# A change to a kernel

A Trainium2 kernel in Tile. Each change is traced through the code before it is run; then its result is given, and at the end why.

## The kernel

This version passes the check below. Parts that the changes do not touch are left out, as marked.

~~~python
from contextlib import ExitStack
import concourse.bass as bass
import concourse.tile as tile
from concourse import mybir
from concourse.masks import make_identity
from concourse._compat import with_exitstack
F32 = mybir.dt.float32
I32 = mybir.dt.int32
AF = mybir.ActivationFunctionType
ALU = mybir.AluOpType
AX = mybir.AxisListType
PSUM = bass.MemoryType.PSUM
DRAM = bass.MemoryType.DRAM
P = 128
NB = 4
NC = 4
NS = 16
CN = NC * NS
CH = 10
KCONV = 4
SL = CH + 1
TW = 20
TM = TW + 1
NE = 8
CAPACITY = int(1.5 * 4 * 512 * 2 / NE)
S_CW, S_CB, S_BDT, S_D, S_NW, S_AL, S_RS = 0, 16, 20, 24, 28, 30, 94
S_ALL = 95
@with_exitstack
def mamba_then_moe(ctx, tc, x, w_in, w_dt, w_bc, w_out, small, w_r, w1, b1, w2, b2, out, capacity=CAPACITY):
    nc = tc.nc
    B, L, DM = x.shape
    KM = DM // P
    G = B // NB
    NTOK = B * L
    NT = NTOK // P
    HF = w1.shape[2]
    NH = HF // P
    NSLOT = NE * capacity
    dram = ctx.enter_context(tc.tile_pool(name="dram", bufs=1, space=DRAM))
    x1_d = dram.tile([NTOK, DM], F32, tag="x1_d", name="x1_d")
    lg_d = dram.tile([NTOK, NE], F32, tag="lg_d", name="lg_d")
    ein_d = dram.tile([NSLOT, DM], F32, tag="ein_d", name="ein_d")
    eo_d = dram.tile([NSLOT, DM], F32, tag="eo_d", name="eo_d")
    const = ctx.enter_context(tc.tile_pool(name="const", bufs=1))
    ident = const.tile([P, P], F32, tag="ident", name="ident")
    make_identity(nc, ident)
    ones = const.tile([P, P], F32, tag="ones", name="ones")
    nc.gpsimd.memset(ones, 1.0)
    tri = const.tile([P, P], F32, tag="tri", name="tri")
    nc.gpsimd.memset(tri, 1.0)
# ... lines 51 to 54 left out
    desc = const.tile([P, NE], F32, tag="desc", name="desc")
    for e in range(NE):
        nc.gpsimd.memset(desc[:, e : e + 1], float(NE - e))
    eps_ln = const.tile([P, 1], F32, tag="eps_ln", name="eps_ln")
    nc.gpsimd.memset(eps_ln, 1e-5)
    gates = const.tile([P, 2, NT], F32, tag="gates", name="gates")
    slot_g = const.tile([P, 2, NT], I32, tag="slot_g", name="slot_g")
    carry = const.tile([P, NE], F32, tag="carry", name="carry")
    nc.gpsimd.memset(carry, 0.0)
    ps_mm = ctx.enter_context(tc.tile_pool(name="ps_mm", bufs=2, space=PSUM))
    def routing(g, route, rows):
        N = NT // 2
        t0 = g * N
        lg = route.tile([P, N, NE], F32, tag="lg", name=f"lg_{g}")
# ... lines 69 to 71 left out
        def wide(v):
            return v.unsqueeze(2).to_broadcast([P, N, NE])
        descb = desc.unsqueeze(1).to_broadcast([P, N, NE])
        def small_tile(tag):
            return route.tile([P, N], F32, tag=tag, name=f"{tag}_{g}")
        def big_tile(tag):
            return route.tile([P, N, NE], F32, tag=tag, name=f"{tag}_{g}")
# ... lines 79 to 106 left out
        within = ps_mm.tile([P, 512], F32, tag="mm", name=f"within_{g}")
        total = ps_mm.tile([P, 512], F32, tag="mm", name=f"total_{g}")
        nc.tensor.matmul(within[:, : N * NE], tri, flat, start=True, stop=True)
        nc.tensor.matmul(total[:, : N * NE], ones, flat, start=True, stop=True)
        tot = route.tile([P, NE, N], F32, tag="tot", name=f"tot_{g}")
# ... lines 112 to 115 left out
        keep_on = route.tile([P, NE, N], F32, tag="keep_on", name=f"keep_on_{g}")
        nc.vector.memset(keep_on, 1.0)
        nc.vector.memset(keep_on[:, :, 0:1], 0.0)
        incl = route.tile([P, NE, N], F32, tag="incl", name=f"incl_{g}")
# ... lines 120 to 137 left out
        slot_s = route.tile([P, 2, N], I32, tag="slot_s", name=f"slot_s_{g}")
# ... lines 139 to 157 left out
        for i in range(N):
            row = rows.tile([P, DM], F32, tag="row", name=f"row_{g}_{i}")
# ... lines 160 to 169 left out
    with ExitStack() as mctx:
        wpool = mctx.enter_context(tc.tile_pool(name="wpool", bufs=1))
        big = mctx.enter_context(tc.tile_pool(name="big", bufs=1))
        pU = mctx.enter_context(tc.tile_pool(name="pU", bufs=4))
        p1 = mctx.enter_context(tc.tile_pool(name="p1", bufs=1))
        p2 = mctx.enter_context(tc.tile_pool(name="p2", bufs=2))
        dbc = mctx.enter_context(tc.tile_pool(name="dbc", bufs=3, space=DRAM))
        ps_u = mctx.enter_context(tc.tile_pool(name="ps_u", bufs=1, space=PSUM))
        ps_b = mctx.enter_context(tc.tile_pool(name="ps_b", bufs=1, space=PSUM))
        ps_y = mctx.enter_context(tc.tile_pool(name="ps_y", bufs=1, space=PSUM))
        ps_n = mctx.enter_context(tc.tile_pool(name="ps_n", bufs=1, space=PSUM))
        zero = p2.tile([P, DM], F32, tag="v", name="zero")
# ... lines 182 to 190 left out
        sm = wpool.tile([P, S_ALL], F32, tag="sm", name="sm")
        nc.sync.dma_start(out=sm, in_=small)
        w_in_sb = wpool.tile([P, KM, 2 * NC * P], F32, tag="w_in", name="w_in_sb")
        nc.sync.dma_start(out=w_in_sb, in_=w_in.rearrange("(k p) o -> p k o", p=P))
        w_dt_sb = wpool.tile([P, NC, NC * P], F32, tag="w_dt", name="w_dt_sb")
        nc.sync.dma_start(out=w_dt_sb, in_=w_dt.rearrange("(k p) o -> p k o", p=P))
        w_bc_sb = wpool.tile([P, NC, 48], F32, tag="w_bc", name="w_bc_sb")
        nc.sync.dma_start(out=w_bc_sb, in_=w_bc.rearrange("(k p) o -> p k o", p=P))
        w_out_sb = wpool.tile([P, NC, DM], F32, tag="w_out", name="w_out_sb")
        nc.sync.dma_start(out=w_out_sb, in_=w_out.rearrange("(k p) o -> p k o", p=P))
        w_r_sb = wpool.tile([P, KM, NE], F32, tag="w_r", name="w_r_sb")
        nc.sync.dma_start(out=w_r_sb, in_=w_r.rearrange("(k p) o -> p k o", p=P))
        brow = wpool.tile([P, P], F32, tag="brow", name="brow")
        nc.gpsimd.memset(brow, 0.0)
        nc.sync.dma_start(
            out=brow[:NC, :], in_=small[:, S_CB : S_CB + NC].rearrange("p o -> o p")
        )
        hd = wpool.tile([P, NC], F32, tag="hd", name="hd")
        def column(value, tag):
            t = wpool.tile([P, 1], F32, tag=tag, name=tag)
            nc.gpsimd.memset(t, value)
            return t
        r_dt = (0.1 - 0.001) / 2.0
        c_dt = (0.1 + 0.001) / 2.0
        k_dt = 0.5 / (r_dt + 1e-8)
        b_tanh = column(-c_dt * k_dt, "b_tanh")
        b_one = column(1.0, "b_one")
        mhalf = wpool.tile([P, NB], F32, tag="mhalf", name="mhalf")
        nc.gpsimd.memset(mhalf, -0.5)
        bound = wpool.tile([P, P], F32, tag="bound", name="bound")
        nc.gpsimd.memset(bound, 1.0 / 400.0)
        a16 = wpool.tile([P, CN], F32, tag="a16", name="a16")
        nc.scalar.activation(a16, sm[:, S_AL : S_AL + CN], AF.Tanh, scale=0.5 / (5.0 + 1e-8))
        nc.scalar.activation(a16, a16, AF.Exp, scale=10.0)
        nc.vector.tensor_scalar(a16, a16, -0.5 / (8.0 + 1e-8), None, ALU.mult)
        scl = wpool.tile([P, 1], F32, tag="scl", name="scl")
        nc.vector.tensor_scalar(scl, sm[:, S_RS : S_RS + 1], -1.0, 80.0, ALU.mult, ALU.min)
        nc.scalar.activation(scl, scl, AF.Exp)
        nc.vector.tensor_scalar(scl, scl, 1.0, None, ALU.add)
        nc.vector.reciprocal(scl, scl)
        nc.vector.tensor_scalar(scl, scl, 0.125, None, ALU.mult)
        nc.vector.tensor_scalar(hd, sm[:, S_D : S_D + NC], 0.5, None, ALU.mult)
        nc.vector.tensor_scalar(w_dt_sb, w_dt_sb, 0.5, None, ALU.mult)
        nc.vector.tensor_scalar(w_bc_sb[:, :, 0:32], w_bc_sb[:, :, 0:32], 0.25, None, ALU.mult)
        nc.vector.tensor_scalar(w_bc_sb[:, :, 32:48], w_bc_sb[:, :, 32:48], 0.5, None, ALU.mult)
        taps = wpool.tile([P, NC * KCONV, P], F32, tag="taps", name="taps")
        for i in range(NC * KCONV):
            nc.vector.tensor_scalar(taps[:, i, :], ident, sm[:, S_CW + i : S_CW + i + 1], None, ALU.mult)
        NDA = 8
        dAs = []
        for i in range(NDA):
            d = big.tile([P, NS * NB, SL], F32, tag=f"dA{i}", name=f"dA{i}")
# ... lines 243 to 245 left out
        for i in range(2):
            t = wpool.tile([48, TW // CH, G, NB, SL], F32, tag=f"cst{i}", name=f"cst{i}")
            nc.vector.memset(t, 1.0)
            cst.append(t)
        windows = [(tb, min(TM, L - tb), min(TW, L - tb)) for tb in range(0, L, TW)]
        NW = len(windows)
        QW = TW // CH * G * NC
        todo = []
        def at(time, what, *args):
            todo.append((time, len(todo), what, args))
        def view(t, n, T):
            return t[:, : n * B * T].rearrange("p (c t b) -> p c t b", c=n, b=B)
        W = [dict() for _ in windows]
        units = {}
        def mm(name):
            return ps_mm.tile([P, 512], F32, tag="mm", name=name)
        hist = (KCONV - 1) * B
        HR = B * TM // 2
        def load(w):
            tb, T, ny = windows[w]
            R = B * T // 2
            W[w]["xt"] = xt = p2.tile([HR, 2, DM], F32, tag="xt", name=f"xt_{w}")
            xw = x[:, tb : tb + T, :].rearrange("b t d -> t b d")
            for i in range(2):
                fetch(xt, xw, R, i)
# ... lines 271 to 285 left out
        def rms(w, step):
            r = W[w]
            R = B * windows[w][1] // 2
            if step == 0:
                r["xn"] = p2.tile([HR, 2, DM], F32, tag="xn", name=f"xn_{w}", bufs=1)
                r["ss"] = p2.tile([P, 2], F32, tag="ss", name=f"ss_{w}")
# ... lines 292 to 305 left out
        def turn(w):
            r = W[w]
            S = B * windows[w][1]
            R = S // 2
            r["ptr"] = ptr = mm(f"ptr_{w}")
            for i in range(2):
                for k in range(KM):
                    nc.tensor.transpose(
                        ptr[:, k * S + i * R : k * S + (i + 1) * R],
                        r["xn"][:R, i, k * P : (k + 1) * P], ident[:R, :R],
                    )
        def turned(w):
            r = W[w]
            S = B * windows[w][1]
            r["xnT"] = xnT = p2.tile([P, KM * B * TM], F32, tag="xnT", name=f"xnT_{w}")
            for k in range(KM):
                nc.scalar.activation(
                    xnT[:, k * S : (k + 1) * S], r["ptr"][:, k * S : (k + 1) * S], AF.Copy,
                    scale=sm[:, S_NW + k : S_NW + k + 1],
                )
        def project(w, half):
            r = W[w]
            S = B * windows[w][1]
# ... lines 329 to 338 left out
        def branch(w, half):
            r = W[w]
            S = B * windows[w][1]
            if half == 0:
                r["xb"] = xb = p1.tile([P, NC, hist + TM * B], F32, tag="xb", name=f"xb_{w}")
# ... lines 344 to 351 left out
            if half == 1 and w + 1 < NW:
                r["xh"] = p2.tile([P, NC, hist], F32, tag="xh", name=f"xh_{w}")
                nc.gpsimd.tensor_copy(r["xh"], r["xb"][:, :, TW * B : TW * B + hist])
        def gate(w, half, step):
            r = W[w]
            S = B * windows[w][1]
            if half == 0 and step == 0:
                r["sg"] = p2.tile([P, NC * B * TM], F32, tag="sg", name=f"sg_{w}")
            cut = r["sg"][:, half * 2 * S : (half + 1) * 2 * S]
            pp = r["pp", 2 + half]
            if step == 0:
                nc.scalar.activation(cut, pp[:, : 2 * S], AF.Tanh, scale=0.5)
            else:
                nc.vector.scalar_tensor_tensor(cut, cut, 1.0, pp[:, : 2 * S], ALU.add, ALU.mult)
        def convolve(w, c):
            r = W[w]
            S = B * windows[w][1]
# ... lines 369 to 379 left out
        def convolved(w, half, step):
            r = W[w]
            S = B * windows[w][1]
            if half == 0 and step == 0:
                r["xc"] = p1.tile([P, NC * B * TM], F32, tag="xc", name=f"xc_{w}")
            cut = r["xc"][:, half * 2 * S : (half + 1) * 2 * S]
            pc = r["pc", half]
            if step == 0:
                nc.scalar.activation(cut, pc[:, : 2 * S], AF.Tanh, scale=0.5)
            else:
                nc.vector.scalar_tensor_tensor(cut, cut, 1.0, pc[:, : 2 * S], ALU.add, ALU.mult)
        def find_bc(w):
            r = W[w]
            S = B * windows[w][1]
            r["pb"] = pb = mm(f"pb_{w}")
            for k in range(NC):
                nc.tensor.matmul(
                    pb[:48, :S], w_bc_sb[:, k, :], r["xc"][:, k * S : (k + 1) * S],
                    start=(k == 0), stop=(k == NC - 1),
                )
        def spread_bc(w):
            tb, T, ny = windows[w]
            r = W[w]
            S = B * T
# ... lines 404 to 406 left out
            r["b_d"] = dbc.tile([TW // CH, G, NS, NB, CH], F32, tag="b_d", name=f"b_d_{w}")
            r["c_d"] = dbc.tile([TW // CH, G, NS, NB, SL], F32, tag="c_d", name=f"c_d_{w}")
# ... lines 409 to 415 left out
            for j in range(nch):
                for g in range(G):
                    nc.sync.dma_start(
                        out=r["b_d"][j, g], in_=cs[:NS, j, g, :, :CH]
                    )
                    nc.sync.dma_start(
# ... lines 422 to 424 left out
            if w == 0:
                b0 = p1.tile([NS, B], F32, tag="b0", name="b0")
                nc.scalar.copy(b0, r["pb"][:NS, :B])
                b0_d = dbc.tile([NS, B], F32, tag="b0_d", name="b0_d")
                nc.sync.dma_start(out=b0_d, in_=b0)
                r["b0"] = p1.tile([P, NS, B], F32, tag="b0b", name="b0b")
# ... lines 431 to 434 left out
        def skip_of(w, c):
            r = W[w]
            S = B * windows[w][1]
            if c == 0:
                r["dx"] = p2.tile([P, NC * B * TM], F32, tag="dx", name=f"dx_{w}")
            nc.gpsimd.tensor_scalar(
                r["dx"][:, c * S : (c + 1) * S], r["xc"][:, c * S : (c + 1) * S],
                hd[:, c : c + 1], None, ALU.mult,
            )
        def find_dt(w, c):
            r = W[w]
            S = B * windows[w][1]
            if c % 2 == 0:
                r["pd"] = mm(f"pd_{w}_{c}")
            for k in range(NC):
                nc.tensor.matmul(
                    r["pd"][:, c % 2 * S : (c % 2 + 1) * S],
                    w_dt_sb[:, k, c * P : (c + 1) * P],
                    r["xc"][:, k * S : (k + 1) * S],
                    start=(k == 0), stop=(k == NC - 1),
                )
        def clip_dt(w, half):
            r = W[w]
            S = B * windows[w][1]
            if half == 0:
                r["sp"] = p1.tile([P, NC * B * TM], F32, tag="sp", name=f"sp_{w}")
            for i in range(2):
                c = 2 * half + i
                nc.vector.tensor_scalar(
                    r["sp"][:, c * S : (c + 1) * S], r["pd"][:, i * S : (i + 1) * S],
                    sm[:, S_BDT + c : S_BDT + c + 1], 30.0, ALU.add, ALU.min,
                )
        def softplus(w):
            sp = W[w]["sp"][:, : NC * B * windows[w][1]]
            nc.scalar.activation(sp, sp, AF.Exp)
            nc.scalar.activation(sp, sp, AF.Ln, bias=b_one)
            r = W[w]
            T = windows[w][1]
            r["dt"] = p1.tile([P, NC * B * TM], F32, tag="dt", name=f"dt_{w}")
            nc.scalar.activation(
                by_sequence(r["dt"], T), view(sp, NC, T).rearrange("p c t b -> p c b t"), AF.Tanh,
                scale=k_dt, bias=b_tanh,
            )
        def by_sequence(t, T):
            return t[:, : NC * B * T].rearrange("p (c b t) -> p c b t", c=NC, b=B)
        def finish_dt(w):
            dt = W[w]["dt"][:, : NC * B * windows[w][1]]
            nc.vector.tensor_scalar(dt, dt, 2.0 * r_dt, c_dt, ALU.mult, ALU.add)
        def weigh_x(w):
            r = W[w]
            T = windows[w][1]
            r["dtx"] = p2.tile([P, NC * B * TM], F32, tag="dtx", name=f"dtx_{w}")
            for c in range(NC):
                nc.gpsimd.tensor_tensor(
                    by_sequence(r["dtx"], T)[:, c],
                    by_sequence(r["dt"], T)[:, c],
                    view(r["xc"], NC, T)[:, c].rearrange("p t b -> p b t"),
                    ALU.mult,
                )
        NTH = 5
        n_th = 0
        def tanhs(w, c, n0, n1):
            nonlocal n_th
            tb, T, ny = windows[w]
            n = min(TW, T - 1)
            r = W[w]
            if n0 == 0:
                r["th", c] = big.tile(
                    [P, NS, B * TW], F32, tag=f"th{n_th % NTH}", name=f"th_{w}_{c}"
                )
                n_th += 1
            dtv = by_sequence(r["dt"], T)
            for i in range(n0, n1):
                cn = c * NS + i
                nc.scalar.activation(
                    r["th", c][:, i, : B * n].rearrange("p (b t) -> p b t", b=B),
                    dtv[:, c, :, 1 : 1 + n], AF.Tanh, scale=a16[:, cn : cn + 1],
                )
        class Unit:
            pass
        def first_states():
            r = W[0]
            dtxv = by_sequence(r["dtx"], windows[0][1])
            for g in range(G):
                v = units[g, -1]
                v.U = pU.tile([P, CN, NB, SL], F32, tag="U", name=f"U_{g}_first")
                v.h_last = v.U[:, :, :, CH]
                seqs = slice(g * NB, (g + 1) * NB)
                for c in range(NC):
                    nc.gpsimd.tensor_tensor(
                        v.h_last[:, c * NS : (c + 1) * NS, :],
                        dtxv[:, c, seqs, 0].unsqueeze(1).to_broadcast([P, NS, NB]),
                        r["b0"][:, :, seqs],
                        ALU.mult,
                    )
                v.nm, v.slot = f"{g}_first", 2 * NB * g
                for step in range(4):
                    norm(v, step)
        norms = ps_n.tile([P, 512], F32, tag="norms", name="norms")
        def norm(v, step):
            if step == 0:
                v.sq = p2.tile([P, NB, CN], F32, tag="sq", name=f"sq_{v.nm}", bufs=1)
                nc.gpsimd.tensor_tensor(
                    v.sq.rearrange("p b x -> p x b"), v.h_last, v.h_last, ALU.mult
                )
            elif step == 1:
                v.part = p2.tile([P, NB], F32, tag="part", name=f"part_{v.nm}")
                nc.vector.tensor_reduce(v.part, v.sq, AX.X, ALU.add)
            elif step == 2:
                v.total = norms[:, v.slot : v.slot + NB]
                nc.tensor.matmul(v.total, bound, v.part, start=True, stop=True)
            elif step == 3:
                v.f = p2.tile([P, NB], F32, tag="f", name=f"f_{v.nm}")
                nc.vector.tensor_scalar(v.f, v.total, 1e-18, None, ALU.add)
                nc.gpsimd.tensor_tensor(v.f, v.f, mhalf, ALU.pow)
            else:
                v.pn = norms[:, v.slot + NB : v.slot + 2 * NB]
                nc.tensor.matmul(v.pn, ident, v.f, start=True, stop=True)
        n_dA = 0
        def expand(v, c):
            nonlocal n_dA
            dA = dAs[n_dA % NDA]
            n_dA += 1
            v.dA[c] = dA
            w, g, su = v.w, v.g, v.su
            if su < CH:
                nc.gpsimd.memset(dA[:, :, 1 + su :], 0.0)
            n = min(TW, windows[w][1] - 1)
            th = W[w]["th", c][:, :, : B * n].rearrange("p n (b t) -> p n b t", b=B)
            nc.scalar.activation(
                dA.rearrange("p (n b) t -> p n b t", b=NB)[:, :, :, 1 : 1 + su],
                th[:, :, g * NB : (g + 1) * NB, v.t0 : v.t0 + su], AF.Exp, scale=16.0,
            )
        def need_b(v):
            v.bb = p2.tile([P, NS * NB * CH], F32, tag="bb", name=f"bb_{v.nm}")
            nc.sync.dma_start(
                out=v.bb,
                in_=W[v.w]["b_d"][v.j, v.g].rearrange("n b t -> (n b t)").partition_broadcast(P),
            )
        def place_b(v):
            pb = ps_b.tile([P, 1024], F32, tag="pbc", name=f"pbc_{v.nm}")
            lo = 512 - NS * NB * CH // 2
            v.pb = pb[:, lo : lo + NS * NB * CH]
            nc.scalar.copy(v.pb, v.bb)
        def scan(v, c):
            if c == 0:
                v.U = pU.tile([P, CN, NB, SL], F32, tag="U", name=f"U_{v.nm}")
                v.h_last = v.U[:, :, :, CH]
            ut = ps_u.tile([P, 1024], F32, tag="u", name=f"u_{v.nm}_{c}")
            lo = 512 - NS * NB * SL // 2
            u = ut[:, lo : lo + NS * NB * SL]
            uv = u.rearrange("p (n b t) -> p n b t", b=NB, t=SL)
            su = v.su
            if su < CH:
                nc.vector.memset(uv[:, :, :, 1 + su :].rearrange("p n b t -> p (n b) t"), 0.0)
            dtx = by_sequence(W[v.w]["dtx"], windows[v.w][1])[
                :, c, v.g * NB : (v.g + 1) * NB, v.t0 + 1 : v.t0 + 1 + su
            ]
            nc.vector.tensor_tensor(
                uv[:, :, :, 1 : 1 + su],
                dtx.unsqueeze(1).to_broadcast([P, NS, NB, su]),
                v.pb.rearrange("p (n b t) -> p n b t", b=NB, t=CH)[:, :, :, :su],
                ALU.mult,
            )
            p = v.before
            nc.vector.scalar_tensor_tensor(
                uv[:, :, :, 0],
                p.pn.unsqueeze(1).to_broadcast([P, NS, NB]), 1.0,
                p.h_last[:, c * NS : (c + 1) * NS, :], ALU.min, ALU.mult,
            )
            nc.vector.tensor_tensor_scan(
                v.U[:, c * NS : (c + 1) * NS].rearrange("p x b t -> p (x b t)"),
                v.dA[c].rearrange("p x t -> p (x t)"), u, 0.0, ALU.mult, ALU.add,
            )
        def need_c(v):
            v.cb = p2.tile([P, NS * NB * SL], F32, tag="cb", name=f"cb_{v.nm}")
            nc.sync.dma_start(
                out=v.cb,
                in_=W[v.w]["c_d"][v.j, v.g].rearrange("n b t -> (n b t)").partition_broadcast(P),
            )
        def times_c(v, c):
            cut = v.U[:, c * NS : (c + 1) * NS].rearrange("p x b t -> p (x b t)")
            nc.gpsimd.tensor_tensor(cut, cut, v.cb, ALU.mult)
        def sum_rest(v, n0, n1):
            ty = v.ty
            if n0 == 0:
                py = ps_y.tile([P, 512], F32, tag="py", name=f"py_{v.nm}")
                v.py = py[:, : NC * NB * ty].rearrange("p (c b t) -> p c b t", c=NC, b=NB)
            Uc = v.U.rearrange("p (c n) b t -> p c n b t", n=NS)
            for n in range(n0, n1):
                nc.tensor.matmul(
                    v.py, ident, Uc[:, :, n, :, 0:ty], start=(n == 0), stop=False
                )
        def sum_last(v):
            ty = v.ty
            r = W[v.w]
            dxv = view(r["dx"], NC, windows[v.w][1]).rearrange("p c t b -> p c b t")
            dxv = dxv[:, :, v.g * NB : (v.g + 1) * NB, v.t0 : v.t0 + ty]
            nc.tensor.matmul(v.py, ident, dxv, start=False, stop=True)
        def gated(v):
            sgv = view(W[v.w]["sg"], NC, windows[v.w][1])
            sgv = sgv[:, :, v.t0 : v.t0 + v.ty, v.g * NB : (v.g + 1) * NB]
            nc.vector.tensor_tensor(sgv, sgv, v.py.rearrange("p c b t -> p c t b"), ALU.mult)
        def load_again(w):
            tb, T, ny = windows[w]
            W[w]["v"] = v = p2.tile([HR, 2, DM], F32, tag="v", name=f"v_{w}")
            xw = x[:, tb : tb + ny, :].rearrange("b t d -> t b d")
            for i in range(2):
                fetch(v, xw, B * ny // 2, i)
        def leave(w, step):
            tb, T, ny = windows[w]
            S = B * T
            r = W[w]
            R = B * ny // 2
# ... lines 649 to 658 left out
            elif step == 1:
# ... lines 660 to 663 left out
                st = p2.tile([P, 2, 6], F32, tag="st", name=f"st_{w}")
                r["mv"] = mv = p2.tile([P, 2, 2], F32, tag="mv", name=f"mv_{w}")
# ... lines 666 to 669 left out
            elif step == 2:
                r["rs"] = rs = p2.tile([P, 2], F32, tag="rs", name=f"rs_{w}")
                r["mr"] = mr = p2.tile([P, 2], F32, tag="mr", name=f"mr_{w}")
# ... lines 673 to 697 left out
            elif step == 5:
                r["vT"] = vT = p2.tile([P, 2 * KM * HR], F32, tag="vT", name=f"vT_{w}", bufs=1)
                nc.scalar.copy(vT[:, : 2 * KM * R], r["pt"][:, : 2 * KM * R])
            elif step == 6:
                r["pl"] = pl = mm(f"pl_{w}")
                for i in range(2):
                    for k in range(KM):
                        nc.tensor.matmul(
                            pl[:R, i * NE : (i + 1) * NE],
                            r["vT"][:, (i * KM + k) * R : (i * KM + k + 1) * R], w_r_sb[:, k, :],
                            start=(k == 0), stop=(k == KM - 1),
                        )
            else:
                lgt = p2.tile([P, 2, NE], F32, tag="lgt", name=f"lgt_{w}")
                nc.scalar.copy(lgt[:R].rearrange("p i e -> p (i e)"), r["pl"][:R, : 2 * NE])
                n = ny // 2
                for i in range(2):
# ... lines 715 to 718 left out
        for w, (tb, T, ny) in enumerate(windows):
            t = w * QW
            nch = (ny + CH - 1) // CH
            at(t - 40, load, w)
            for i, d in enumerate((-31.7, -30.9, -28.2)):
                at(t + d, rms, w, i)
            at(t - 27.4, turn, w)
            at(t - 26.5, turned, w)
            at(t - 26.2, project, w, 0)
            at(t - 25.4, branch, w, 0)
            at(t - 25.2, project, w, 1)
            at(t - 24.4, branch, w, 1)
            for c, d in enumerate((-23.2, -22.2, -21.2, -20.2)):
                at(t + d, convolve, w, c)
            at(t - 21.5, convolved, w, 0, 0)
            at(t - 20.9, convolved, w, 0, 1)
            at(t - 19.5, convolved, w, 1, 0)
            at(t - 18.9, convolved, w, 1, 1)
            at(t - 18.8, find_bc, w)
            at(t - 17.8, spread_bc, w)
            for c, d in enumerate((-17.8, -16.8, -15.8, -14.9)):
                at(t + d, find_dt, w, c)
            at(t - 15.9, clip_dt, w, 0)
            at(t - 14.4, clip_dt, w, 1)
            for c in range(NC):
                at(t - 8.5 + 0.9 * c, skip_of, w, c)
            at(t - 14.3, softplus, w)
            at(t - 12.6, finish_dt, w)
            at(t - 12.3, weigh_x, w)
            if w == 0:
                at(t - 12.0, first_states)
            starts = [-12.5, -7.8, -5.6, -3.3]
            ends = [-7.8, -5.6, -3.3, -1.1]
            for c in range(NC):
                for i in range(0, NS, 2):
                    at(t + starts[c] + (ends[c] - starts[c]) * i / NS, tanhs, w, c, i, i + 2)
            at(t + 2.4, project, w, 2)
            at(t + 3.5, gate, w, 0, 0)
            at(t + 4.1, gate, w, 0, 1)
            at(t + 3.6, project, w, 3)
            at(t + 4.5, gate, w, 1, 0)
            at(t + 5.1, gate, w, 1, 1)
            at(t + 18, load_again, w)
            for step, d in enumerate((24.4, 25.9, 26.3, 27.3, 28.2, 28.8, 29.6, 30.2)):
                at(t + d, leave, w, step)
            for j in range(nch):
                for g in range(G):
                    v = Unit()
                    v.w, v.j, v.g, v.nm = w, j, g, f"{g}_{w}_{j}"
                    v.t0 = j * CH
                    v.ty, v.su = min(CH, ny - v.t0), min(CH, T - 1 - v.t0)
                    v.dA = {}
                    last = tb + v.t0 + v.ty == L
                    n = w * (TW // CH) + j
                    v.slot = 2 * NB * (G * ((n + 1) % 2) + g)
                    units[g, n] = v
                    q = t + NC * (G * j + g)
                    def start(v=v, n=n):
                        v.before = units[v.g, n - 1]
                    at(q - 5.0, need_b, v)
                    at(q - 0.35, place_b, v)
                    at(q - 0.05, start)
                    at(q + 1.5, need_c, v)
                    for c in range(NC):
                        at(q + c - 3.9, expand, v, c)
                        at(q + c, scan, v, c)
                        at(q + c + 4.2, times_c, v, c)
                    if not last:
                        for step, d in enumerate((4.1, 4.7, 4.95, 5.7, 7.5)):
                            at(q + d, norm, v, step)
                    for i in range(4):
                        at(q + 8.6 + i, sum_rest, v, i * NS // 4, (i + 1) * NS // 4)
                    at(q + 11.75, sum_last, v)
                    at(q + 12.2, gated, v)
        with tc.manual_schedule():
            for g in range(G):
                units[g, -1] = Unit()
                at(NC * g - 0.5, norm, units[g, -1], 4)
            todo.sort(key=lambda e: (e[0], e[1]))
            for _, _, what, args in todo:
                what(*args)
    with ExitStack() as rctx:
        route = rctx.enter_context(tc.tile_pool(name="route", bufs=2))
        rows = rctx.enter_context(tc.tile_pool(name="rows", bufs=4))
# ... lines 803 to 805 left out
    NSB = blk // P
    with ExitStack() as ectx:
        wp = ectx.enter_context(tc.tile_pool(name="ew", bufs=2))
        hp = ectx.enter_context(tc.tile_pool(name="eh", bufs=2))
        ps_e = ectx.enter_context(tc.tile_pool(name="ps_e", bufs=4, space=PSUM))
        b1s = hp.tile([P, NE * NH], F32, tag="b1s", name="b1s", bufs=1)
        nc.sync.dma_start(out=b1s, in_=b1)
        for e in range(NE):
            w1s = wp.tile([P, KM, HF], F32, tag="w1s", name=f"w1s_{e}")
            nc.sync.dma_start(out=w1s, in_=w1[e].rearrange("(k p) h -> p k h", p=P))
            w2s = wp.tile([P, NH, DM], F32, tag="w2s", name=f"w2s_{e}")
            nc.scalar.dma_start(out=w2s, in_=w2[e].rearrange("(k p) o -> p k o", p=P))
            b2s = wp.tile([P, DM], F32, tag="b2s", name=f"b2s_{e}")
            nc.sync.dma_start(out=b2s, in_=b2[e].partition_broadcast(P))
            for t in range(capacity // blk):
                nm = f"{e}_{t}"
                at = e * capacity + t * blk
                xe = hp.tile([P, NSB, DM], F32, tag="xe", name=f"xe_{nm}", bufs=3)
# ... lines 824 to 826 left out
                xeT = hp.tile([P, KM, blk], F32, tag="xeT", name=f"xeT_{nm}")
                for k in range(KM):
                    pt = ps_mm.tile([P, 512], F32, tag="mm", name=f"ept_{nm}_{k}")
# ... lines 830 to 834 left out
                hT = hp.tile([P, NH, blk], F32, tag="hT", name=f"hT_{nm}")
                for c in range(NH):
                    ph = ps_e.tile([P, 512], F32, tag="ph", name=f"ph_{nm}_{c}")
# ... lines 838 to 847 left out
                oe = hp.tile([P, NSB, DM], F32, tag="oe", name=f"oe_{nm}")
                for s in range(NSB):
                    po = ps_mm.tile([P, 512], F32, tag="mm", name=f"epo_{nm}_{s}")
# ... lines 851 to 859 left out
    with tc.tile_pool(name="comb", bufs=4) as cp:
        for i in range(NT):
            row = cp.tile([P, DM], F32, tag="row1", name=f"row1_{i}")
            nc.sync.dma_start(out=row, in_=x1_d[i * P : (i + 1) * P, :])
            for k in range(2):
                got = cp.tile([P, DM], F32, tag=f"got{k}", name=f"got{k}_{i}")
# ... lines 866 to 876 left out
            st = cp.tile([P, 6], F32, tag="st2", name=f"st2_{i}")
            nc.vector.bn_stats(st, row)
            mv = cp.tile([P, 2], F32, tag="mv2", name=f"mv2_{i}")
            nc.vector.bn_aggr(mv, st)
            rs = cp.tile([P, 1], F32, tag="rs2", name=f"rs2_{i}")
# ... lines 882 to 887 left out
    def chunks(v, n):
        v = np.asarray(v)
        return v.reshape(n, P, -1).transpose(1, 0, 2).reshape(P, -1)
# ... lines 891 to 921 left out
def build(arrays, capacity=CAPACITY):
    import concourse.bacc as bacc
    nc = bacc.Bacc("TRN2", target_bir_lowering=False, num_devices=1)
    args = [
        nc.dram_tensor(f"in_{k}", a.shape, mybir.dt.from_np(a.dtype), kind="ExternalInput").ap()
        for k, a in arrays.items()
    ]
    B, L, DM = arrays["x"].shape
    out = nc.dram_tensor("out_y", (B * L, DM), F32, kind="ExternalOutput").ap()
    with tile.TileContext(nc) as tc:
        mamba_then_moe(tc, *args, out, capacity=capacity)
    return nc
def kernel(**inputs):
    import numpy as np
    from concourse.bass_utils import run_bass_kernel_spmd
    arrays = {k: np.ascontiguousarray(v) for k, v in laid_out(inputs).items()}
    nc = build(arrays)
    r = run_bass_kernel_spmd(nc, [{f"in_{k}": a for k, a in arrays.items()}], core_ids=[0])
    return r.results[0]["out_y"].reshape(arrays["x"].shape)
~~~

## The check

Each version is built for the chip and then run in the instruction-level simulator with its race detector on. The run must end, and the outputs must be finite and agree with the reference within bounds. A version can fail by a data race, a semaphore race, a deadlock, NaN or inf, wrong values, a read of memory that it has not written, or a refusal by the build. The simulator fills memory that was never written with NaN and refuses most reads of bytes that still belong to an earlier tile. Tile gives a tile its slot at its first write; tiles of one tag take their slots in the order in which the code first writes them, while other ready work may be reordered; a deadlock over slots is found when the kernel is built.

## Change 1, to the kernel above

~~~diff
--- before.py
+++ after.py
@@ -25,6 +25,36 @@
 CAPACITY = int(1.5 * 4 * 512 * 2 / NE)
 S_CW, S_CB, S_BDT, S_D, S_NW, S_AL, S_RS = 0, 16, 20, 24, 28, 30, 94
 S_ALL = 95
+WHEN = {
+    "load": (-40,),
+    "rms": (-31.7, -30.9, -28.2),
+    "turn": (-27.4,),
+    "turned": (-26.5,),
+    "project": (-26.2, -25.2, 2.4, 3.6),
+    "branch": (-25.4, -24.4),
+    "convolve": (-23.2, -22.2, -21.2, -20.2),
+    "convolved": (-21.5, -20.9, -19.5, -18.9),
+    "find_bc": (-18.8,),
+    "spread_bc": (-17.8,),
+    "find_dt": (-17.8, -16.8, -15.8, -14.9),
+    "clip_dt": (-15.9, -14.4),
+    "skip_of": (-8.5, -7.6, -6.7, -5.8),
+    "softplus": (-14.3,),
+    "weigh_x": (-12.3,),
+    "place_dtx": (-3.0, 1.0),
+    "tanhs": (-12.5, -7.8, -5.6, -3.3, -1.1),
+    "gate": (3.5, 4.1, 4.5, 5.1),
+    "load_again": (18,),
+    "leave": (24.4, 25.9, 26.3, 27.3, 28.2, 28.8, 29.6, 30.2),
+    "need_b": -4.5,
+    "need_c": 1.5,
+    "expand": -3.9,
+    "times_c": 4.2,
+    "norm": (4.1, 4.6, 4.99, 5.19, 7.5),
+    "sum_rest": (8.6, 9.6, 10.6, 11.6),
+    "sum_last": 11.75,
+    "gated": 12.2,
+}
 @with_exitstack
 def mamba_then_moe(ctx, tc, x, w_in, w_dt, w_bc, w_out, small, w_r, w1, b1, w2, b2, out, capacity=CAPACITY):
     nc = tc.nc
@@ -223,6 +253,12 @@
         nc.scalar.activation(a16, sm[:, S_AL : S_AL + CN], AF.Tanh, scale=0.5 / (5.0 + 1e-8))
         nc.scalar.activation(a16, a16, AF.Exp, scale=10.0)
         nc.vector.tensor_scalar(a16, a16, -0.5 / (8.0 + 1e-8), None, ALU.mult)
+        a_dt = wpool.tile([P, CN], F32, tag="a_dt", name="a_dt")
+        nc.vector.tensor_scalar(a_dt, a16, 2.0 * r_dt, None, ALU.mult)
+        a_c = wpool.tile([P, CN], F32, tag="a_c", name="a_c")
+        nc.vector.tensor_scalar(a_c, a16, c_dt, None, ALU.mult)
+        cap = wpool.tile([P, NC], F32, tag="cap", name="cap")
+        nc.vector.tensor_scalar(cap, sm[:, S_BDT : S_BDT + NC], -1.0, 30.0, ALU.mult, ALU.add)
         scl = wpool.tile([P, 1], F32, tag="scl", name="scl")
         nc.vector.tensor_scalar(scl, sm[:, S_RS : S_RS + 1], -1.0, 80.0, ALU.mult, ALU.min)
         nc.scalar.activation(scl, scl, AF.Exp)
@@ -231,7 +267,7 @@
         nc.vector.tensor_scalar(scl, scl, 0.125, None, ALU.mult)
         nc.vector.tensor_scalar(hd, sm[:, S_D : S_D + NC], 0.5, None, ALU.mult)
         nc.vector.tensor_scalar(w_dt_sb, w_dt_sb, 0.5, None, ALU.mult)
-        nc.vector.tensor_scalar(w_bc_sb[:, :, 0:32], w_bc_sb[:, :, 0:32], 0.25, None, ALU.mult)
+        nc.vector.tensor_scalar(w_bc_sb[:, :, 0:32], w_bc_sb[:, :, 0:32], 0.5 * r_dt, None, ALU.mult)
         nc.vector.tensor_scalar(w_bc_sb[:, :, 32:48], w_bc_sb[:, :, 32:48], 0.5, None, ALU.mult)
         taps = wpool.tile([P, NC * KCONV, P], F32, tag="taps", name="taps")
         for i in range(NC * KCONV):
@@ -437,8 +473,10 @@
             S = B * windows[w][1]
             if c == 0:
                 r["dx"] = p2.tile([P, NC * B * TM], F32, tag="dx", name=f"dx_{w}")
+            T = windows[w][1]
             nc.gpsimd.tensor_scalar(
-                r["dx"][:, c * S : (c + 1) * S], r["xc"][:, c * S : (c + 1) * S],
+                by_sequence(r["dx"], T)[:, c],
+                view(r["xc"], NC, T)[:, c].rearrange("p t b -> p b t"),
                 hd[:, c : c + 1], None, ALU.mult,
             )
         def find_dt(w, c):
@@ -458,15 +496,17 @@
             S = B * windows[w][1]
             if half == 0:
                 r["sp"] = p1.tile([P, NC * B * TM], F32, tag="sp", name=f"sp_{w}")
-            for i in range(2):
-                c = 2 * half + i
-                nc.vector.tensor_scalar(
-                    r["sp"][:, c * S : (c + 1) * S], r["pd"][:, i * S : (i + 1) * S],
-                    sm[:, S_BDT + c : S_BDT + c + 1], 30.0, ALU.add, ALU.min,
-                )
+            nc.vector.tensor_tensor(
+                r["sp"][:, 2 * half * S : 2 * (half + 1) * S].rearrange("p (c x) -> p c x", c=2),
+                r["pd"][:, : 2 * S].rearrange("p (c x) -> p c x", c=2),
+                cap[:, 2 * half : 2 * half + 2].unsqueeze(2).to_broadcast([P, 2, S]), ALU.min,
+            )
         def softplus(w):
             sp = W[w]["sp"][:, : NC * B * windows[w][1]]
-            nc.scalar.activation(sp, sp, AF.Exp)
+            S = B * windows[w][1]
+            for c in range(NC):
+                cut = sp[:, c * S : (c + 1) * S]
+                nc.scalar.activation(cut, cut, AF.Exp, bias=sm[:, S_BDT + c : S_BDT + c + 1])
             nc.scalar.activation(sp, sp, AF.Ln, bias=b_one)
             r = W[w]
             T = windows[w][1]
@@ -477,19 +517,16 @@
             )
         def by_sequence(t, T):
             return t[:, : NC * B * T].rearrange("p (c b t) -> p c b t", c=NC, b=B)
-        def finish_dt(w):
-            dt = W[w]["dt"][:, : NC * B * windows[w][1]]
-            nc.vector.tensor_scalar(dt, dt, 2.0 * r_dt, c_dt, ALU.mult, ALU.add)
         def weigh_x(w):
             r = W[w]
             T = windows[w][1]
-            r["dtx"] = p2.tile([P, NC * B * TM], F32, tag="dtx", name=f"dtx_{w}")
+            r["dtx"] = p2.tile([P, NC * B * TM], F32, tag="dtx", name=f"dtx_{w}", bufs=1)
             for c in range(NC):
-                nc.gpsimd.tensor_tensor(
+                nc.gpsimd.scalar_tensor_tensor(
                     by_sequence(r["dtx"], T)[:, c],
-                    by_sequence(r["dt"], T)[:, c],
+                    by_sequence(r["dt"], T)[:, c], 0.5 * c_dt / r_dt,
                     view(r["xc"], NC, T)[:, c].rearrange("p t b -> p b t"),
-                    ALU.mult,
+                    ALU.add, ALU.mult,
                 )
         NTH = 5
         n_th = 0
@@ -508,7 +545,8 @@
                 cn = c * NS + i
                 nc.scalar.activation(
                     r["th", c][:, i, : B * n].rearrange("p (b t) -> p b t", b=B),
-                    dtv[:, c, :, 1 : 1 + n], AF.Tanh, scale=a16[:, cn : cn + 1],
+                    dtv[:, c, :, 1 : 1 + n], AF.Tanh,
+                    scale=a_dt[:, cn : cn + 1], bias=a_c[:, cn : cn + 1],
                 )
         class Unit:
             pass
@@ -527,29 +565,32 @@
                         r["b0"][:, :, seqs],
                         ALU.mult,
                     )
-                v.nm, v.slot = f"{g}_first", 2 * NB * g
+                v.nm = f"{g}_first"
                 for step in range(4):
                     norm(v, step)
-        norms = ps_n.tile([P, 512], F32, tag="norms", name="norms")
         def norm(v, step):
             if step == 0:
-                v.sq = p2.tile([P, NB, CN], F32, tag="sq", name=f"sq_{v.nm}", bufs=1)
-                nc.gpsimd.tensor_tensor(
-                    v.sq.rearrange("p b x -> p x b"), v.h_last, v.h_last, ALU.mult
-                )
+                v.sq = p2.tile([P, CN, NB], F32, tag="sq", name=f"sq_{v.nm}", bufs=1)
+                nc.gpsimd.tensor_tensor(v.sq, v.h_last, v.h_last, ALU.mult)
             elif step == 1:
-                v.part = p2.tile([P, NB], F32, tag="part", name=f"part_{v.nm}")
-                nc.vector.tensor_reduce(v.part, v.sq, AX.X, ALU.add)
+                v.total = ps_n.tile([P, 512], F32, tag="total", name=f"total_{v.nm}")
+                for c in range(NC):
+                    nc.tensor.matmul(
+                        v.total[:, : NS * NB], bound,
+                        v.sq[:, c * NS : (c + 1) * NS].rearrange("p n b -> p (n b)"),
+                        start=(c == 0), stop=(c == NC - 1),
+                    )
             elif step == 2:
-                v.total = norms[:, v.slot : v.slot + NB]
-                nc.tensor.matmul(v.total, bound, v.part, start=True, stop=True)
+                v.f = p2.tile([P, NB], F32, tag="f", name=f"f_{v.nm}")
+                nc.vector.tensor_reduce(
+                    v.f, v.total[:, : NS * NB].rearrange("p (n b) -> p b n", b=NB), AX.X, ALU.add
+                )
             elif step == 3:
-                v.f = p2.tile([P, NB], F32, tag="f", name=f"f_{v.nm}")
-                nc.vector.tensor_scalar(v.f, v.total, 1e-18, None, ALU.add)
+                nc.gpsimd.tensor_scalar(v.f, v.f, 1e-18, None, ALU.add)
                 nc.gpsimd.tensor_tensor(v.f, v.f, mhalf, ALU.pow)
             else:
-                v.pn = norms[:, v.slot + NB : v.slot + 2 * NB]
-                nc.tensor.matmul(v.pn, ident, v.f, start=True, stop=True)
+                v.pf = W[v.next_w]["pdt", v.g][:, NC * NB * TM : NC * NB * TM + NB]
+                nc.scalar.copy(v.pf, v.f)
         n_dA = 0
         def expand(v, c):
             nonlocal n_dA
@@ -571,11 +612,13 @@
                 out=v.bb,
                 in_=W[v.w]["b_d"][v.j, v.g].rearrange("n b t -> (n b t)").partition_broadcast(P),
             )
-        def place_b(v):
-            pb = ps_b.tile([P, 1024], F32, tag="pbc", name=f"pbc_{v.nm}")
-            lo = 512 - NS * NB * CH // 2
-            v.pb = pb[:, lo : lo + NS * NB * CH]
-            nc.scalar.copy(v.pb, v.bb)
+        def place_dtx(w, g):
+            T = windows[w][1]
+            W[w]["pdt", g] = pdt = ps_b.tile([P, 512], F32, tag=f"pdt{g}", name=f"pdt_{w}_{g}")
+            nc.scalar.copy(
+                pdt[:, : NC * NB * T].rearrange("p (c b t) -> p c b t", c=NC, b=NB),
+                by_sequence(W[w]["dtx"], T)[:, :, g * NB : (g + 1) * NB, :],
+            )
         def scan(v, c):
             if c == 0:
                 v.U = pU.tile([P, CN, NB, SL], F32, tag="U", name=f"U_{v.nm}")
@@ -587,19 +630,20 @@
             su = v.su
             if su < CH:
                 nc.vector.memset(uv[:, :, :, 1 + su :].rearrange("p n b t -> p (n b) t"), 0.0)
-            dtx = by_sequence(W[v.w]["dtx"], windows[v.w][1])[
-                :, c, v.g * NB : (v.g + 1) * NB, v.t0 + 1 : v.t0 + 1 + su
-            ]
+            T = windows[v.w][1]
+            dtx = W[v.w]["pdt", v.g][:, : NC * NB * T].rearrange(
+                "p (c b t) -> p c b t", c=NC, b=NB
+            )[:, c, :, v.t0 + 1 : v.t0 + 1 + su]
             nc.vector.tensor_tensor(
                 uv[:, :, :, 1 : 1 + su],
                 dtx.unsqueeze(1).to_broadcast([P, NS, NB, su]),
-                v.pb.rearrange("p (n b t) -> p n b t", b=NB, t=CH)[:, :, :, :su],
+                v.bb.rearrange("p (n b t) -> p n b t", b=NB, t=CH)[:, :, :, :su],
                 ALU.mult,
             )
             p = v.before
             nc.vector.scalar_tensor_tensor(
                 uv[:, :, :, 0],
-                p.pn.unsqueeze(1).to_broadcast([P, NS, NB]), 1.0,
+                p.pf.unsqueeze(1).to_broadcast([P, NS, NB]), 1.0,
                 p.h_last[:, c * NS : (c + 1) * NS, :], ALU.min, ALU.mult,
             )
             nc.vector.tensor_tensor_scan(
@@ -628,7 +672,7 @@
         def sum_last(v):
             ty = v.ty
             r = W[v.w]
-            dxv = view(r["dx"], NC, windows[v.w][1]).rearrange("p c t b -> p c b t")
+            dxv = by_sequence(r["dx"], windows[v.w][1])
             dxv = dxv[:, :, v.g * NB : (v.g + 1) * NB, v.t0 : v.t0 + ty]
             nc.tensor.matmul(v.py, ident, dxv, start=False, stop=True)
         def gated(v):
@@ -719,48 +763,37 @@
         for w, (tb, T, ny) in enumerate(windows):
             t = w * QW
             nch = (ny + CH - 1) // CH
-            at(t - 40, load, w)
-            for i, d in enumerate((-31.7, -30.9, -28.2)):
-                at(t + d, rms, w, i)
-            at(t - 27.4, turn, w)
-            at(t - 26.5, turned, w)
-            at(t - 26.2, project, w, 0)
-            at(t - 25.4, branch, w, 0)
-            at(t - 25.2, project, w, 1)
-            at(t - 24.4, branch, w, 1)
-            for c, d in enumerate((-23.2, -22.2, -21.2, -20.2)):
-                at(t + d, convolve, w, c)
-            at(t - 21.5, convolved, w, 0, 0)
-            at(t - 20.9, convolved, w, 0, 1)
-            at(t - 19.5, convolved, w, 1, 0)
-            at(t - 18.9, convolved, w, 1, 1)
-            at(t - 18.8, find_bc, w)
-            at(t - 17.8, spread_bc, w)
-            for c, d in enumerate((-17.8, -16.8, -15.8, -14.9)):
-                at(t + d, find_dt, w, c)
-            at(t - 15.9, clip_dt, w, 0)
-            at(t - 14.4, clip_dt, w, 1)
-            for c in range(NC):
-                at(t - 8.5 + 0.9 * c, skip_of, w, c)
-            at(t - 14.3, softplus, w)
-            at(t - 12.6, finish_dt, w)
-            at(t - 12.3, weigh_x, w)
+            def each(what, name, *more):
+                for d, args in zip(WHEN[name], more):
+                    at(t + d, what, w, *args)
+            halves = [(0,), (1,)]
+            quads = [(0,), (1,), (2,), (3,)]
+            twice = [(0, 0), (0, 1), (1, 0), (1, 1)]
+            each(load, "load", ())
+            each(rms, "rms", *quads[:3])
+            each(turn, "turn", ())
+            each(turned, "turned", ())
+            each(project, "project", *quads)
+            each(branch, "branch", *halves)
+            each(convolve, "convolve", *quads)
+            each(convolved, "convolved", *twice)
+            each(find_bc, "find_bc", ())
+            each(spread_bc, "spread_bc", ())
+            each(find_dt, "find_dt", *quads)
+            each(clip_dt, "clip_dt", *halves)
+            each(skip_of, "skip_of", *quads)
+            each(softplus, "softplus", ())
+            each(weigh_x, "weigh_x", ())
+            each(place_dtx, "place_dtx", *halves)
             if w == 0:
                 at(t - 12.0, first_states)
-            starts = [-12.5, -7.8, -5.6, -3.3]
-            ends = [-7.8, -5.6, -3.3, -1.1]
             for c in range(NC):
+                d0, d1 = WHEN["tanhs"][c : c + 2]
                 for i in range(0, NS, 2):
-                    at(t + starts[c] + (ends[c] - starts[c]) * i / NS, tanhs, w, c, i, i + 2)
-            at(t + 2.4, project, w, 2)
-            at(t + 3.5, gate, w, 0, 0)
-            at(t + 4.1, gate, w, 0, 1)
-            at(t + 3.6, project, w, 3)
-            at(t + 4.5, gate, w, 1, 0)
-            at(t + 5.1, gate, w, 1, 1)
-            at(t + 18, load_again, w)
-            for step, d in enumerate((24.4, 25.9, 26.3, 27.3, 28.2, 28.8, 29.6, 30.2)):
-                at(t + d, leave, w, step)
+                    at(t + d0 + (d1 - d0) * i / NS, tanhs, w, c, i, i + 2)
+            each(gate, "gate", *twice)
+            each(load_again, "load_again", ())
+            each(leave, "leave", *[(i,) for i in range(8)])
             for j in range(nch):
                 for g in range(G):
                     v = Unit()
@@ -770,30 +803,30 @@
                     v.dA = {}
                     last = tb + v.t0 + v.ty == L
                     n = w * (TW // CH) + j
-                    v.slot = 2 * NB * (G * ((n + 1) % 2) + g)
+                    v.next_w = (n + 1) * CH // TW
                     units[g, n] = v
                     q = t + NC * (G * j + g)
                     def start(v=v, n=n):
                         v.before = units[v.g, n - 1]
-                    at(q - 5.0, need_b, v)
-                    at(q - 0.35, place_b, v)
+                    at(q + WHEN["need_b"], need_b, v)
                     at(q - 0.05, start)
-                    at(q + 1.5, need_c, v)
+                    at(q + WHEN["need_c"], need_c, v)
                     for c in range(NC):
-                        at(q + c - 3.9, expand, v, c)
+                        at(q + c + WHEN["expand"], expand, v, c)
                         at(q + c, scan, v, c)
-                        at(q + c + 4.2, times_c, v, c)
+                        at(q + c + WHEN["times_c"], times_c, v, c)
                     if not last:
-                        for step, d in enumerate((4.1, 4.7, 4.95, 5.7, 7.5)):
+                        for step, d in enumerate(WHEN["norm"]):
                             at(q + d, norm, v, step)
-                    for i in range(4):
-                        at(q + 8.6 + i, sum_rest, v, i * NS // 4, (i + 1) * NS // 4)
-                    at(q + 11.75, sum_last, v)
-                    at(q + 12.2, gated, v)
+                    for i, d in enumerate(WHEN["sum_rest"]):
+                        at(q + d, sum_rest, v, i * NS // 4, (i + 1) * NS // 4)
+                    at(q + WHEN["sum_last"], sum_last, v)
+                    at(q + WHEN["gated"], gated, v)
         with tc.manual_schedule():
             for g in range(G):
-                units[g, -1] = Unit()
-                at(NC * g - 0.5, norm, units[g, -1], 4)
+                v = units[g, -1] = Unit()
+                v.next_w, v.g = 0, g
+                at(NC * g - 0.5, norm, v, 4)
             todo.sort(key=lambda e: (e[0], e[1]))
             for _, _, what, args in todo:
                 what(*args)
~~~

### Trace

1. The diff, hunk by hunk.
- `WHEN` tabulates the schedule offsets. `need_b` moves from -5.0 to -4.5, the norm steps move to 4.1/4.6/4.99/5.19/7.5, and `place_dtx` is new at -3.0 and 1.0.
- `a_dt`, `a_c` and `cap` are new in `wpool`. The B columns of `w_bc_sb` are scaled by `0.5 * r_dt`.
- `skip_of` and `sum_last` switch `dx` to (c b t) layout.
- `clip_dt` becomes one min, and the bias moves into the Exp.
- `finish_dt` goes; `weigh_x` and `tanhs` absorb it. `dtx` gets `bufs=1`.
- The norm moves its n-sum after the matmul, in PSUM tag `total`. The factor goes to `v.pf`, inside tile `pdt{g}`.
- `place_b` goes and `place_dtx` comes, so `scan` reads `pdt` (PSUM) and `bb` (SBUF).
- Schedule loops become `each`; `v.slot` becomes `v.next_w`.

2. Sizes. `xt` is `[HR, 2, DM]` with `HR = B * TM // 2`, and two groups fit the time table: QW = 2·2·4 = 16, the last unit starts at t+12, its `gated` is at t+24.2, and `leave` starts at t+24.4. So G = 2, B = 8 and S ≤ 168. The sequence length L is not printed; with L = 256 (2048 tokens, as `CAPACITY` suggests) there are 13 windows, the last with tb = 240, T = 16 and units su = 10 and su = 5.

3. Do the new constants precede use? `r_dt` and `c_dt` are assigned before `b_tanh`, above the `a16` lines, and `sm` is loaded earlier. `a_dt` follows the last write of `a16`. All three are written by VectorE in full before `tanhs` or `clip_dt` reads them.

4. Is the algebra of dt preserved? Formerly dt = 2r·th + c, and `tanhs` took tanh(a16·dt). Now scale `a_dt` = 2r·a16 and bias `a_c` = c·a16 give the same argument; the Trainium skill's ScalarE page states func(scale·in + bias) with [128,1] operands allowed. `weigh_x` gives (th + 0.5c/r)·xc, which is old dtx/(2r). The B scale goes from 0.25 to 0.5r = 0.25·2r, so the product with `b_d` is unchanged. `b0` comes from the same `pb[:NS]` and carries the same factor, so first states agree too. Part of `spread_bc` is left out; the printed part sends `cs[:NS]` to `b_d`.

5. Softplus: min(pd + b, 30) = min(pd, 30 − b) + b. `cap` is −b + 30, and the Exp for each c has bias `sm[:, S_BDT + c ...]`. Shapes are [P, 2, S] on all three operands, with one PSUM input (`pd`). For half 0 the clip at -15.9 comes before `find_dt` c=2 rebinds `r["pd"]` at -15.8, so the bytes are those of c = 0, 1.

6. `dx` layout. The writer fills `by_sequence(r["dx"], T)[:, c]`, [P, 8, T], from xc transposed to (b t). The reader takes `by_sequence(...)[:, :, g*NB.., t0..]`, shaped (c b t) as `v.py`. Writer and reader agree. `skip_of` of window w+2 is at t+23.5, ahead of the last `sum_last` of w at t+23.75. GpSimd therefore waits for PE. PE's inputs there are `times_c` up to t+19.2, ahead of that wait on GpSimd, so no cycle forms.

7. Does `bufs=1` for `dtx` close a loop? `weigh_x(w+1)` is at t+3.7. Readers of window w are `first_states` (-12.0, only w = 0) and `place_dtx` at t−3 and t+1. All precede t+3.7, and `scan` no longer reads `dtx`.

8. `pdt` life, g = 0: written at t−3, scanned at t..t+3 and t+8..t+11, with the next tile at t+13. g = 1: written at t+1, scanned at t+4..t+7 and t+12..t+15, next at t+17. Each tag has one slot, and every reader comes before the next first write, so the ACT copy waits only on earlier VectorE work.

9. Who writes `pf`, and where? Columns 336..339 of 512 lie beyond NC·NB·T ≤ 336. For the initial units, `next_w` = 0: copies at −0.5 and 3.5 follow `place_dtx` at −3 and 1.0. Middle case, w = 5, j = 0: n = 10, next_w = 110//20 = 5, the same tile. With j = 1, n = 11, next_w = 6; for g = 0 the copy is at t+15.5 after the placement at t+13, and for g = 1 at t+19.5 after t+17. The reading scans start at t+16 and t+20. The last unit runs no norm, so no W index past the end is touched. With L = 256, T = 16 in the final window fills 256 columns, and the gap is never read: the scan slice ends at t0+1+su ≤ T.

10. Could ACT writing `pf` collide with VectorE reading the same bank? The skill's PSUM page makes any two engines on one bank × quadrant at the same time an error. Both accesses are to one tile; Tile serializes same-bank pairs of two engines within a tensor. The copy at q+7.5 also lies between the scans of that group, which end at q+3 and resume at q+8.

11. Norm values. `sq` is [P, CN, NB]; each c slice flattens to 64 columns (n b), and four matmuls accumulate with start at c = 0 in a bank holding nothing else. `v.total` is summed over n by "p (n b) -> p b n", giving [P, 4]. This equals the old sum over x followed by `bound`. GpSimd then touches only `f` and `mhalf`, both in SBUF, which suits its lack of PSUM access. `f` has two buffers: the third, at 4.99, follows the copies at −0.5 and 3.5. `sq` at 4.1 precedes `times_c` at 4.2.

12. `bb` is now read until q+3 instead of q−0.35. With two buffers the unit at q+8 loads at q+3.5, after scan c = 3. The DMA's wait is on an earlier VectorE instruction.

13. Operand rules: the scan multiply has `pdt` in PSUM and `bb` in SBUF; the column-0 multiply has `pf` in PSUM and `h_last` in SBUF. Each has a single PSUM input. `gpsimd.scalar_tensor_tensor` in `weigh_x` has only SBUF operands; whether that engine has the form, the Trainium skill does not say.

14. Space. PSUM banks: 2 mm, 2 u, 1 + 1 `pdt`, 1 y, 1 total, 8 in all. SBUF loses a 2688-byte `dtx` buffer and gains about 528 bytes.

15. `each` zips offsets and arguments: project pairs −26.2/0, −25.2/1, 2.4/2, 3.6/3; the tanhs borders reproduce the old starts and ends. No call is dropped except `finish_dt`, which `weigh_x` and `tanhs` absorb, and `place_b`, whose output nothing reads now.

16. Weighing: no fault was met. The riskiest access is `p.pf` read across a window border, closed by `v.next_w = (n + 1) * CH // TW` with placement 2.5 units before the copy. The GpSimd operand form leaves some doubt. The forecast is a pass.

Verdict before the run: it passes the check (chance of passing: 85 in 100).

### Result

The version was refused by the build.

~~~text
ValueError: I-360: Engine Pool is invalid for TensorScalarPtr instruction. Must be DVE. A scalar_tensor_tensor runs only on the Vector engine (DVE), and the compiler refuses the program. Use nc.vector.scalar_tensor_tensor
  line 971, in kernel: nc = build(arrays)
  line 965, in build: mamba_then_moe(tc, *args, out, capacity=capacity)
  line 832, in mamba_then_moe: what(*args)
  line 525, in weigh_x: nc.gpsimd.scalar_tensor_tensor(
~~~

## Trying a fix

The message says that a `scalar_tensor_tensor`, built as TensorScalarPtr, runs only on the Vector engine, and that the one in `weigh_x` was given to Pool. The change set this off by turning `nc.gpsimd.tensor_tensor` into `nc.gpsimd.scalar_tensor_tensor`, so that `0.5 * c_dt / r_dt` is added to `dt` before the multiply by `xc`. Step 13 raised this form as a doubt and left it open. A repair can supply the same add and multiply on an engine that has the form. Going back to a plain product would lose the constant that `finish_dt` used to add. Issuing the instruction from `nc.vector` keeps the fused form and needs no second pass over `dtx`. The other printed uses, in `gate`, `convolved` and `scan`, are already on VectorE, so the slip stands only here.

~~~diff
--- before.py
+++ after.py
@@ -523,5 +523,5 @@
             r["dtx"] = p2.tile([P, NC * B * TM], F32, tag="dtx", name=f"dtx_{w}", bufs=1)
             for c in range(NC):
-                nc.gpsimd.scalar_tensor_tensor(
+                nc.vector.scalar_tensor_tensor(
                     by_sequence(r["dtx"], T)[:, c],
                     by_sequence(r["dt"], T)[:, c], 0.5 * c_dt / r_dt,
~~~

VectorE has this form, and `dt`, `xc` and `dtx` are all SBUF operands, so the refusal goes. The new risk is order: `weigh_x` of window w+1, at t+3.7, now makes VectorE wait for ACT's last read of the single `dtx` buffer, `place_dtx` at t+1. That copy waits only on VectorE scans issued before it, so no cycle forms. No tile is added. A second build refusal or a value fault hidden by this one remains possible; a pass is expected. Chance of passing: 87 in 100.

The patched version passed the check.

The pass confirms that the engine was the fault; the patched version was not run on a chip. The patch cures the fault and keeps the fused add and multiply, but gives up `weigh_x` on GpSimd. A GpSimd `tensor_scalar` add before the `tensor_tensor` would keep it there, untested. "That copy waits only on VectorE scans" is false: it also needs its own window's `weigh_x`, an earlier VectorE write, so no cycle follows.

## Why change 1 failed

The deciding rule comes from the build's message: a `scalar_tensor_tensor` belongs to the Vector engine alone. Before the change, `weigh_x` gave GpSimd a plain `tensor_tensor` with `ALU.mult`, a form which that engine has, and `finish_dt` did the affine step on VectorE. Folding that step into the product is what called for the other instruction.

On a chip. The build refuses this version, so no program exists and nothing reaches a chip.

The trace in hindsight. Step 13 met the deciding line and left it open: "whether that engine has the form". Step 16 then forecast a pass on top of it. The printed code gave a warning. Every other printed call of this form, in `gate`, `convolved` and `scan`, is `nc.vector.scalar_tensor_tensor`, while the printed GpSimd arithmetic uses only `tensor_tensor` and `tensor_scalar`. The new call was thus the only printed one of its kind on that engine, which alone proves nothing but makes it the leading suspect. The patched version brings it in line with the others. Step 8 is false where it says that the ACT copy waits only on earlier VectorE work: the copy also reads `dtx`, which `weigh_x` of the same window writes, on GpSimd in this version. That write stands earlier in the schedule, at t-12.3, so no cycle follows.

One small omission. Step 14 leaves out that `norm` also drops the `part` tile, a small saving that does not change its conclusion.

To carry over. When a change fuses work into `scalar_tensor_tensor`, check that the engine it is issued on is Vector; a Pool form is refused when the kernel is built.
